# A change to a kernel

A Trainium2 kernel in Tile. Each change is traced through the code before it is run; then its result is given, and at the end why.

## The inputs

From the reference program:

~~~python
kernel_name = 'mk_xattn_seq_d1_seqx_r2_3ba68d'
~~~

The reference program's inputs, by name, type and shape:

~~~text
x: float32 [2, 2048, 512]
ctx_1024: float32 [2, 154, 512]
mask_BxS2_ik0: int32 [2, 154]
L0_xattn_ln0_w: float32 [512]
L0_xattn_ln0_b: float32 [512]
L0_xattn_qkv_w: float32 [1536, 512]
L0_xattn_sa_proj_w: float32 [512, 512]
L0_xattn_ln1_w: float32 [512]
L0_xattn_ln1_b: float32 [512]
L0_xattn_q_w: float32 [512, 512]
L0_xattn_k_w: float32 [512, 512]
L0_xattn_v_w: float32 [512, 512]
L0_xattn_ca_proj_w: float32 [512, 512]
L0_xattn_ln2_w: float32 [512]
L0_xattn_ln2_b: float32 [512]
L0_xattn_fc1_w: float32 [2048, 512]
L0_xattn_fc1_b: float32 [2048]
L0_xattn_fc2_w: float32 [512, 2048]
L0_xattn_fc2_b: float32 [512]
~~~

## The kernel

This version passes the check below. Parts that the changes do not touch are left out, as marked.

~~~python
import itertools
from contextlib import ExitStack
import concourse.bass as bass
import concourse.tile as tile
from concourse import mybir
from concourse._compat import with_exitstack
from concourse.masks import make_identity
F32 = mybir.dt.float32
F32R = mybir.dt.float32r
BF16 = mybir.dt.bfloat16
F16 = mybir.dt.float16
I32 = mybir.dt.int32
AF = mybir.ActivationFunctionType
ALU = mybir.AluOpType
AX = mybir.AxisListType
PSUM = bass.MemoryType.PSUM
P = 128
B, N, DIM = 2, 2048, 512
# ... lines 19 to 24 stand in the diff
BLK = 512
NBLK = N // BLK
TT = BLK // P
BLOCKS = [(b, n) for b in range(B) for n in range(NBLK)]
SCALE = HD ** -0.5
EPS = 1e-5
C1, C2 = 3.0, 11.0 / 128.0
GMAX = 40.0
KROWS = 3 * HD + 1
class Block:
    def __init__(self, ctx, tc, ins, out):
        self.ctx, self.tc, self.nc = ctx, tc, tc.nc
        self.i, self.out = ins, out
        nc = self.nc
        cp = ctx.enter_context(tc.tile_pool(name="const", bufs=1, reuse_waits="tile"))
        self.cp = cp
        self.ident = cp.tile([P, P], F32, name="ident")
        make_identity(nc, self.ident)
        self.nhalf = cp.tile([P, TT], F32, name="nhalf")
# ... lines 44 to 49 left out
    def split_chunk(self, stage, name, w, src, kc, c, n, tag="wst", bufs=None, eng=None,
                    hi_act=False):
        nc = self.nc
        st = stage.tile([P, n], F32, name=f"{name}_st_{kc}_{c}", tag=tag, bufs=bufs)
# ... lines 54 to 65 left out
    def norm(self, wk, xt, tag):
        nc = self.nc
        st = wk.tile([P, TT, 6], F32, f"st{tag}", "lnst")
# ... lines 69 to 80 left out
    def norm_T(self, wk, mm, z, which, tag):
# ... lines 82 to 84 left out
        for kc in range(KC):
# ... lines 86 to 96 left out
            nc.scalar.activation(zf, pt, AF.Identity,
                                 scale=self.lnp[:, 2 * which, kc:kc + 1],
                                 bias=self.lnp[:, 2 * which + 1, kc:kc + 1])
# ... lines 100 to 102 left out
    def split(self, pool, src, shape, tag):
        nc = self.nc
        hi = pool.tile(shape, F32R, name=f"h{tag}", tag="sph")
        lo = pool.tile(shape, F32R, name=f"l{tag}", tag="spl")
        nc.vector.tensor_copy(hi, src)
        nc.gpsimd.tensor_sub(lo, src, hi.bitcast(F32))
        return hi, lo
    def prod(self, pt, stat, mov, kcs=KC, start=True, stop=True):
        nc = self.nc
        k = 0
        for kc in range(kcs):
            for a, b in ((0, 0), (0, 1), (1, 0)):
                nc.tensor.matmul(pt, stat(kc)[a], mov(kc)[b], start=start and k == 0,
                                 stop=stop and k == 3 * kcs - 1)
                k += 1
class Work:
    TAGS = {"xt": 2, "z": 1, "zh": 2, "zl": 2, "g": 4, "gh": 3, "gl": 3}
    def __init__(self, pool, **bufs):
        self.pool, self.bufs = pool, {**self.TAGS, **bufs}
    def tile(self, shape, dtype, name, tag):
        return self.pool.tile(shape, dtype, name=name, tag=tag, bufs=self.bufs.get(tag, 2))
class Later:
    def __init__(self, lag):
        self.lag, self.queue = lag, []
    def add(self, f):
        self.queue.append(f)
        while len(self.queue) > self.lag:
            self.queue.pop(0)()
    def flush(self):
        while self.queue:
            self.queue.pop(0)()
class Fast:
    def __init__(self, ctx, blk):
        self.blk = blk
        tc, nc = blk.tc, blk.nc
        cp = ctx.enter_context(tc.tile_pool(name="fconst", bufs=1, side="right"))
# ... lines 139 to 146 stand in the diff
            for s, c in ((0, C1), (1, C2)):
                nc.gpsimd.memset(self.csq[HD * i:HD * (i + 1), s, i:i + 1], c)
        self.sel = cp.tile([P, 47], F32, name="sel")
        nc.vector.memset(self.sel, 0.0)
        nc.vector.memset(self.sel[:, 15:16], 1.0)
        nc.vector.memset(self.sel[:, 31:32], 1.0)
        self.QS = tc.dram_tile([B, 2, DIM, N], F16, name="QS")
        self.KS = tc.dram_tile([B, 2, DIM, N], F16, name="KS")
        self.G = tc.dram_tile([B, HEADS, N], F16, name="G")
        self.RD = tc.dram_tile([B, HEADS, N], F32, name="RD")
        self.SA = tc.dram_tile([B, HEADS, NBLK, HD, BLK], F32, name="SA")
    def split16(self, pool, pt, scale, n, tag, htag="gh"):
# ... lines 159 to 162 left out
        nc.vector.scalar_tensor_tensor(hl[:, 1, :], pt, scale, hl[:, 0, :], ALU.mult, ALU.subtract)
        nc.gpsimd.tensor_mul(sq, hl[:, 0, :], hl[:, 0, :])
        return hl, sq
    def norms(self, pt, s, sqs):
        for f in range(KC):
            self.blk.nc.tensor.matmul(pt[HD * f:HD * (f + 1), :], self.csq[:, s, :], sqs[f], start=True, stop=True,
                                      tile_position=(0, HD * f))
    def put_norms(self, dst, src):
        for f in range(KC):
            self.blk.nc.sync.dma_start(dst[4 * f:4 * f + 4], src[HD * f:HD * f + 4])
    def project(self, V):
        blk, tc, nc, ins = self.blk, self.blk.tc, self.blk.nc, self.blk.i
        with ExitStack() as es:
            wp = es.enter_context(tc.tile_pool(name="f1w", bufs=1, reuse_waits="tile"))
            sp = es.enter_context(tc.tile_pool(name="f1s", bufs=2, reuse_waits="tile"))
            wk = Work(sp, xt=1, g=3)
            ps = es.enter_context(tc.tile_pool(name="f1p", bufs=6, space=PSUM, reuse_waits="tile"))
            pn = es.enter_context(tc.tile_pool(name="f1n", bufs=1, space=PSUM, reuse_waits="tile"))
            mm = lambda name: ps.tile([P, BLK], F32, name=name, tag="mm")
            blocks = [(b, n) for b in range(B) for n in range(NBLK)]
            zs, xs = {}, {}
            def load(i):
                b, n = blocks[i]
                xs[i] = wk.tile([P, TT, DIM], F32, f"xfa{i}", "xt")
                for tt in range(TT):
                    r = n * BLK + tt * P
                    nc.sync.dma_start(xs[i][:, tt, :], ins["x"][b, r:r + P, :])
            def prep(i):
                zs[i] = blk.norm_T(wk, None if i else mm, blk.norm(wk, xs[i], f"fa{i}"), 0, f"fa{i}")
# ... lines 192 to 200 left out
            for i, (b, n) in enumerate(blocks):
# ... lines 202 to 204 left out
                if n == 0:
                    gq = sp.tile([P, N], F32, name=f"gq{b}", tag="gq", bufs=1)
                    km = sp.tile([P, NBLK + 1], F32, name=f"km{b}", tag="km")
# ... lines 208 to 212 left out
                for s, D in ((0, self.QS), (1, self.KS)):
                    nms.append(pn.tile([P, BLK], F32, name=f"n{t}_{s}", tag=f"n{s}"))
# ... lines 215 to 217 left out
                        pt = ps.tile([P, BLK], F32, name=f"pq{t}_{s}{f}", tag="mm")
# ... lines 219 to 228 left out
                    pt = ps.tile([P, BLK], F32, name=f"pv{t}_{tt}", tag="mm")
# ... lines 230 to 239 left out
                g16 = sp.tile([P, N], F16, name=f"g16{b}", tag="g16", bufs=1)
# ... lines 241 to 247 left out
        self.st[i] = K, Q
# ... lines 249 to 258 left out
    def attend(self, V, at):
        blk, tc, nc = self.blk, self.blk.tc, self.blk.nc
        with ExitStack() as es:
            qp = es.enter_context(tc.tile_pool(name="f2q", bufs=1, reuse_waits="tile"))
            sp = es.enter_context(tc.tile_pool(name="f2s", bufs=2, reuse_waits="tile"))
            pss = es.enter_context(tc.tile_pool(name="f2ps", bufs=2, space=PSUM, reuse_waits="tile"))
            psa = es.enter_context(tc.tile_pool(name="f2pa", bufs=1, space=PSUM, reuse_waits="tile"))
            NK, NQ, GRP, RING = N // P, N // 512, 3, 6
            ring = qp.tile([P, RING * NQ, 512], F32, name="ring")
            self.alloc_operands(qp, 1)
            st, sums = {"rest": []}, []
            LAST = B * HEADS - 1
            def bank(name, i):
                return psa.tile([P, 512], F32, name=name, tag=f"bank{i % 2}")
            def weigh(i, k):
                b, h = divmod(i, HEADS)
                r = slice(h * HD, (h + 1) * HD)
                c = (i * NK + k) % RING * NQ
                pk = ring[:, c:c + NQ, :]
                if k == 0:
                    st["av"] = bank(f"av{i}", i)
                    st["d"] = sp.tile([P, NQ, 512], F32, name=f"acc{i}", tag="acc")
                    st["p"] = sp.tile([P, NQ, 512], F32, name=f"accp{i}", tag="accp", bufs=1)
                    st["pd"] = st["pp"] = None
                av = st["av"]
                for q in range(NQ):
                    nc.tensor.matmul(av[32 * q:32 * q + 32, :], V[b][:, k, r], pk[:, q, :],
                                     start=k == 0, stop=k == NK - 1, tile_position=(0, 32 * q))
                w = "p" if k in (1, 3, 5, 8, 10, 12) else "d"
                e = nc.gpsimd if w == "p" else nc.vector
                if i == LAST and k >= NK - 2:
                    st["rest"].append(pk)
                elif st["p" + w] is None:
                    st["p" + w] = pk
                else:
                    e.tensor_add(st[w], st["p" + w], pk)
                    st["p" + w] = st[w]
                if k == NK - 1:
                    ao = sp.tile([P, 512], F32, name=f"ao{i}", tag="ao", bufs=1)
                    nc.vector.tensor_copy(ao, av)
                    nc.sync.dma_start(self.SA[b, h].rearrange("q d c -> (q d) c"), ao)
                    if i < LAST:
                        nc.vector.tensor_add(st["d"], st["d"], st["p"])
                        sums.append((i, [st["d"]]))
                    else:
                        sums.append((i, [st["d"], st["p"]] + st["rest"]))
            def total():
                i, accs = sums.pop(0)
                b, h = divmod(i, HEADS)
                den = bank(f"den{i}", i)
                for j, acc in enumerate(accs):
                    for q in range(NQ):
                        nc.tensor.matmul(den[32 * q:32 * q + 32, :], self.sel[:, 15 - h:47 - h], acc[:, q, :],
                                         start=j == 0, stop=j == len(accs) - 1, tile_position=(0, 32 * q))
                if h == 0:
                    st["den"] = sp.tile([P, 512], F32, name=f"dens{b}", tag="dens", bufs=1)
                    nc.vector.tensor_copy(st["den"], den)
                    return
                nc.vector.tensor_add(st["den"], st["den"], den)
                if h == HEADS - 1:
                    rd = st["den"]
                    nc.vector.reciprocal(rd, rd)
                    for q in range(NQ):
                        (nc.scalar if b else nc.sync).dma_start(self.RD[b, :, q * 512:(q + 1) * 512],
                                                                rd[32 * q:32 * q + HEADS, :])
# ... lines 324 to 333 left out
            for c in range(B * HEADS * NK * NQ):
# ... lines 335 to 343 left out
                if not group:
                    st["s"] = pss.tile([P, GRP, 512], F32, name=f"s{c}", tag="s")
# ... lines 346 to 354 left out
    def load_sa(self, pool, i):
        nc = self.blk.nc
        b, n = divmod(i, NBLK)
        tok = slice(n * BLK, (n + 1) * BLK)
        sa = pool.tile([P, KC, BLK], F32, name=f"sa3_{i}", tag="sa")
        rd = self.f3r.tile([P, KC, BLK], F32, name=f"rd3_{i}", tag="rd")
        for j in range(4):
            js = slice(j * HD, (j + 1) * HD)
            nc.sync.dma_start(sa[js], self.SA[b, j::4, n].rearrange("f d c -> d f c"))
            nc.sync.dma_start(rd[js], self.RD[b, j::4, tok].rearrange("(o f) t -> o f t", o=1)
                              .to_broadcast([HD, KC, BLK]))
        return sa, rd
    def split_sa(self, i, sa, rd):
        nc, sp = self.blk.nc, self.f3r
        ah = sp.tile([P, KC, BLK], F32R, name=f"ah3_{i}", tag="ah")
        al = sp.tile([P, KC, BLK], F32R, name=f"al3_{i}", tag="al")
        for f in range(KC):
            nc.vector.tensor_mul(sa[:, f, :], sa[:, f, :], rd[:, f, :])
            nc.vector.tensor_copy(ah[:, f, :], sa[:, f, :])
            (nc.vector if f % 2 else nc.gpsimd).tensor_sub(al[:, f, :], sa[:, f, :], ah[:, f, :].bitcast(F32))
        return ah, al
    def query(self, wk, banks, W, x1, A):
# ... lines 377 to 383 stand in the diff
                nc.sync.dma_start(X[i], rows(ins["x"], i))
            def proj(i):
                xt, (ah, al) = X[i], A.pop(i)
                for tt in range(TT):
                    pt = mm(f"pb3_{i}{tt}")
                    blk.prod(pt, lambda kc: (ah[:, kc, tt * P:(tt + 1) * P], al[:, kc, tt * P:(tt + 1) * P]),
                             lambda kc: [a[:, kc, :] for a in W["sa"]])
                    nc.vector.tensor_add(xt[:, tt, :], xt[:, tt, :], pt)
                T[i] = blk.norm(wk, xt, f"q3_{i}")
            def turn(i):
                T[i] = blk.norm_T(wk, mm, T[i], 1, f"q3_{i}")
            def queries(i, mm):
                b, n = BLOCKS[i]
                tok = slice(n * BLK, (n + 1) * BLK)
                zh, zl = T.pop(i)
                nm, sqs = banks.tile(f"n3_{i}", "den"), []
# ... lines 400 to 406 stand in the diff
                    pt = mm(f"pq3_{i}{f}")
                    for k in range(0, KC, 2):
                        blk.prod(pt, lambda kc: [w[:, k + kc, f * P:(f + 1) * P] for w in W["q"]],
                                 lambda kc: (zh[:, k + kc, :], zl[:, k + kc, :]), 2, k == 0, k == 2)
                        if k == 0:
                            yield
                    hl, sq = self.split16(sp, pt, SCALE, BLK, f"q3_{i}_{f}")
                    nc.sync.dma_start(self.QS[b, :, f * P:(f + 1) * P, tok].rearrange("s p t -> p s t"), hl)
                    sqs.append(sq)
                    later.add(close if f == KC - 1 else lambda: None)
                    yield
            later = Later(1)
            n = len(BLOCKS)
            load_x(0)
            A[1] = self.load_sa(sp, 1)
            for i in range(n + 2):
                if i + 1 < n:
                    load_x(i + 1)
                if i + 2 < n:
                    A[i + 2] = self.load_sa(sp, i + 2)
                if i < n:
                    proj(i)
                if i + 1 < n:
                    A[i + 1] = self.split_sa(i + 1, *A[i + 1])
                if i < n:
                    nc.sync.dma_start(rows(x1, i), X.pop(i))
                if i - 2 == n - 1:
                    self.load_q2(wk, 0)
# ... lines 435 to 448 stand in the diff
                if 0 <= i - 1 < n:
                    turn(i - 1)
            later.flush()
# ... lines 452 to 468 stand in the diff
                nc.vector.tensor_scalar_mul(dst, dst, -10000.0)
# ... lines 470 to 475 stand in the diff
            HW = DIM // 2
            sqs = []
            for wn, c in (("k", 0), ("k", 1), ("v", 0), ("v", 1)):
                w = blk.alloc_weight(sp, "fkv", KC, HW)
                for kc in range(KC):
                    blk.split_chunk(sp, f"f{wn}{c}", w, ins[f"{wn}_wT"][:, :, c * HW:(c + 1) * HW], kc, 0, HW,
                                    eng=nc.gpsimd)
                for _ in range(12):
# ... lines 484 to 496 stand in the diff
                    pt = bank[0](f"pk2{f}")[:, :B * S2]
                    blk.prod(pt, lambda kc: [a[:, kc, g * P:(g + 1) * P] for a in w],
                             lambda kc: (ch[:, kc, :], cl[:, kc, :]))
                    hl, sq = self.split16(sp, pt, 1.0, B * S2, f"k2{f}")
                    sqs.append(sq)
                    for i in range(4):
                        for s, o in ((0, 0), (1, 1), (0, 2)):
                            nc.sync.dma_start(K2[o * HD:(o + 1) * HD, 4 * f + i, :],
                                              hl[i * HD:(i + 1) * HD, s, :])
                    yield
            nm = bank[0]("nk2")[:, :B * S2]
# ... lines 508 to 522 stand in the diff
        tok = slice(n * BLK, (n + 1) * BLK)
        for half in range(2):
            hs = slice(half * HEADS // 2, (half + 1) * HEADS // 2)
            fs = slice(half * DIM // 2, (half + 1) * DIM // 2)
            q2 = wk.tile([KROWS, HEADS // 2, BLK], F16, f"q4_{i}{half}", ("zh", "z", "zh")[(2 * i + half) % 3])
            for s, at in ((0, 0), (0, 1), (1, 2)):
                nc.sync.dma_start(q2[at * HD:(at + 1) * HD],
# ... lines 530 to 562 stand in the diff
                r = wk.tile([P, BLK], F32, f"r4_{i}", "g")
                nc.vector.reciprocal(r, den)
                rd = rds.pop(i)
                for j in range(4):
                    nc.sync.dma_start(RD2[i, j], r[32 * j:32 * j + KC, :])
# ... lines 568 to 596 stand in the diff
                if half == 0:
                    pb[0] = banks.tile(f"pb4_{i}{tt}", "mm")
                blk.prod(pb[0], lambda kc: (ah[:, 2 * half + kc, tt * P:(tt + 1) * P],
                                            al[:, 2 * half + kc, tt * P:(tt + 1) * P]),
                         lambda kc: [a[:, 2 * half + kc, :] for a in wc], KC // 2, half == 0, half == 1)
                if half == 1:
                    nc.vector.tensor_add(xt[:, tt, :], xt[:, tt, :], pb[0])
                    if tt == TT - 1:
                        nc.sync.dma_start(rows(x2, i), xt)
            wc = blk.alloc_weight(wp, "fca", KC, DIM)
# ... lines 607 to 634 stand in the diff
                    if (i, f) in at:
                        at[i, f]()
            tail()
            for tt in range(TT):
                for half in range(2):
                    proj(n - 1, tt, half)
    def verdict(self):
        blk, tc, nc = self.blk, self.blk.tc, self.blk.nc
        for b in range(B):
            nc.vector.tensor_reduce(self.fl[:, B + b:B + b + 1], self.nq2[:, b, :], AX.X, ALU.max)
        nc.vector.tensor_add(self.fl[:, B:], self.fl[:, B:], self.km2)
        with tc.tile_pool(name="fv", bufs=1) as cp:
            m = cp.tile([P, 1], F32, name="vm")
            nc.vector.tensor_reduce(m, self.fl, AX.X, ALU.max)
            FD = tc.dram_tile([P, 1], F32, name="FD")
            nc.sync.dma_start(FD, m)
            r = cp.tile([1, P], F32, name="vr")
            nc.sync.dma_start(r, FD.rearrange("h o -> o h"))
            v = cp.tile([1, P], F32, name="vv")
# ... lines 654 to 658 left out
def general_attention(blk, x1, tag):
    tc, nc, ins = blk.tc, blk.nc, blk.i
# ... lines 661 to 663 left out
    with ExitStack() as es:
        vp = es.enter_context(tc.tile_pool(name=f"{tag}v", bufs=1, reuse_waits="tile"))
        V = [vp.tile([P, N // P, DIM], F32, name=f"{tag}V{b}") for b in range(B)]
        with ExitStack() as e1:
            wp = e1.enter_context(tc.tile_pool(name=f"{tag}w1", bufs=1, reuse_waits="tile"))
            sp = e1.enter_context(tc.tile_pool(name=f"{tag}s1", bufs=2, reuse_waits="tile"))
            ps = e1.enter_context(tc.tile_pool(name=f"{tag}p1", bufs=4, space=PSUM, reuse_waits="tile"))
            wh, wl = blk.split_weight(wp, sp, f"{tag}qkv", ins["qkv_wT"], KC, 3 * DIM, 512)
            for b in range(B):
                for n in range(NBLK):
                    t = f"{tag}a{b}_{n}"
                    xt = sp.tile([P, TT, DIM], F32, name=f"x{t}", tag="xt")
                    nc.sync.dma_start(xt, ins["x"][b, n * BLK:(n + 1) * BLK, :].rearrange("(t p) d -> p t d", p=P))
                    mm = lambda name: ps.tile([P, BLK], F32, name=name, tag="mm")
                    zh, zl = blk.norm_T(Work(sp), mm, blk.norm(Work(sp), xt, t), 0, t)
                    for f in range(8):
                        pt = ps.tile([P, BLK], F32, name=f"pq{t}_{f}", tag="mm")
# ... lines 681 to 687 left out
                        pt = ps.tile([P, BLK], F32, name=f"pv{t}_{tt}", tag="mm")
# ... lines 689 to 691 left out
        with ExitStack() as e2:
            qp = e2.enter_context(tc.tile_pool(name=f"{tag}q2", bufs=2, reuse_waits="tile"))
            pss = e2.enter_context(tc.tile_pool(name=f"{tag}ps", bufs=1, space=PSUM, reuse_waits="tile"))
            pst = e2.enter_context(tc.tile_pool(name=f"{tag}pt", bufs=2, space=PSUM, reuse_waits="tile"))
            for b in range(B):
                for h in range(HEADS):
# ... lines 698 to 702 left out
                    ot = qp.tile([P, N // P, HD], F32, name=f"o{t}", tag="o")
# ... lines 704 to 728 left out
    with ExitStack() as es:
        wp = es.enter_context(tc.tile_pool(name=f"{tag}w3", bufs=1, reuse_waits="tile"))
        sp = es.enter_context(tc.tile_pool(name=f"{tag}s3", bufs=1, reuse_waits="tile"))
        ps = es.enter_context(tc.tile_pool(name=f"{tag}p3", bufs=4, space=PSUM, reuse_waits="tile"))
        W = {}
        for n in ("sa", "q", "k", "v", "ca"):
            W[n] = blk.split_weight(wp, sp, f"{tag}{n}", ins[f"{n}_wT"], KC, DIM, 512)
        ch, cl = blk.split_weight(wp, sp, f"{tag}c", ins["ctxT"], KC, B * S2, B * S2)
        K2 = wp.tile([P, KC, B * S2], F32, name=f"{tag}K2")
        for f in range(KC):
            pt = ps.tile([P, B * S2], F32, name=f"{tag}pk{f}", tag="mm")
# ... lines 740 to 742 left out
        V2 = wp.tile([KT2, B, 2, DIM], F32, name=f"{tag}V2")
# ... lines 744 to 746 left out
                pt = ps.tile([KT2, DIM], F32, name=f"{tag}pv{b}{j}", tag="mm")
# ... lines 748 to 750 left out
        mi = wp.tile([P, B * S2], mybir.dt.int32, name=f"{tag}mi")
        nc.sync.dma_start(mi, ins["mask"].rearrange("(o b) s -> o (b s)", o=1).to_broadcast([P, B * S2]))
        bias = wp.tile([P, B, S2], F32, name=f"{tag}bias")
# ... lines 754 to 756 left out
        for b in range(B):
            for n in range(NBLK):
                t = f"{tag}c{b}_{n}"
                xt = sp.tile([P, TT, DIM], F32, name=f"x{t}", tag="xt")
# ... lines 761 to 764 left out
                def add_proj(src, w):
                    aT = sp.tile([P, KC, BLK], F32, name=f"aT{t}{w}", tag="aT")
                    for kc in range(KC):
                        pt = ps.tile([P, BLK], F32, name=f"pa{t}{w}{kc}", tag="mm")
# ... lines 769 to 771 left out
                    ah, al = blk.split(sp, aT, [P, KC, BLK], f"{t}{w}")
                    for tt in range(TT):
                        pt = ps.tile([P, DIM], F32, name=f"pb{t}{w}{tt}", tag="mm")
# ... lines 775 to 779 left out
                mm = lambda name: ps.tile([P, BLK], F32, name=name, tag="mm")
                zh, zl = blk.norm_T(wk, mm, blk.norm(wk, xt, t), 1, t)
                q2 = sp.tile([P, KC, BLK], F32, name=f"q2{t}", tag="q2")
                for f in range(KC):
                    pt = ps.tile([P, BLK], F32, name=f"pq{t}{f}", tag="mm")
# ... lines 785 to 787 left out
                ca = sp.tile([P, TT, DIM], F32, name=f"ca{t}", tag="sa")
                for tt in range(TT):
                    for h in range(HEADS):
                        u = f"{t}_{tt}_{h}"
                        r, f = HD * (h % 4), h // 4
                        s = ps.tile([P, S2], F32, name=f"s{u}", tag="mm")
                        nc.tensor.matmul(s, q2[r:r + HD, f, tt * P:(tt + 1) * P],
                                         K2[r:r + HD, f, b * S2:(b + 1) * S2], start=True, stop=True)
                        sb = sp.tile([P, S2], F32, name=f"sb{u}", tag="sb", bufs=2)
                        nc.vector.tensor_add(sb, s, bias[:, b, :])
                        m = sp.tile([P, 4], F32, name=f"m{u}", tag="m", bufs=2)
                        nc.vector.tensor_reduce(m[:, 0:1], sb, AX.X, ALU.max)
                        nc.vector.tensor_scalar_mul(m[:, 1:2], m[:, 0:1], -1.0)
                        p = sp.tile([P, S2], F32, name=f"p{u}", tag="p", bufs=2)
                        nc.scalar.activation(p, sb, AF.Exp, bias=m[:, 1:2], accum_out=m[:, 2:3])
                        nc.vector.reciprocal(m[:, 3:4], m[:, 2:3])
                        pt = ps.tile([KT2, 2, P], F32, name=f"pp{u}", tag="mm")
                        for j in range(2):
                            nc.tensor.transpose(pt[:, j, :], p[:, j * KT2:(j + 1) * KT2], blk.ident)
                        pT = sp.tile([KT2, 2, P], F32, name=f"pT{u}", tag="pT", bufs=2)
                        nc.scalar.copy(pT, pt)
                        o = ps.tile([P, HD], F32, name=f"o{u}", tag="o", bufs=2)
                        for j in range(2):
                            nc.tensor.matmul(o, pT[:, j, :], V2[:, b, j, h * HD:(h + 1) * HD],
                                             start=j == 0, stop=j == 1)
                        nc.vector.tensor_scalar_mul(ca[:, tt, h * HD:(h + 1) * HD], o, m[:, 3:4])
# ... lines 814 to 824 stand in the diff
def rows(a, i):
    b, n = BLOCKS[i]
    return a[b, n * BLK:(n + 1) * BLK, :].rearrange("(t p) d -> p t d", p=P)
class Mlp:
    def __init__(self, blk, wk, early, mm, banks, x, tag):
        self.blk, self.wk, self.mm, self.banks, self.x, self.tag = blk, wk, mm, banks, x, tag
        nc, ins = blk.nc, blk.i
        self.early, self.late = early, None
        self.W, self.T = {}, {}
    def weight(self, pool, j, c):
        blk, t = self.blk, f"{self.tag}w{j}{c}"
        src = blk.i["fc1_wT"][:, :, c * DIM:(c + 1) * DIM] if j == 1 else blk.i["fc2_wT"][:, 4 * c:4 * c + 4, :]
        self.W[j, c] = w = blk.alloc_weight(pool, t, KC, DIM)
        for kc in range(KC):
            blk.split_chunk(self.wk.pool, t, w, src, kc, 0, DIM, "g", 4, blk.nc.gpsimd if j == 1 else None)
    def begin(self):
        blk = self.blk
# ... lines 842 to 846 left out
        blk.nc.sync.dma_start(self.b2, blk.i["fc2_b"].to_broadcast([P, DIM]))
    def load(self, i):
        self.T[i] = xt = self.wk.tile([P, TT, DIM], F32, f"x{self.tag}5_{i}", "xt")
        self.blk.nc.sync.dma_start(xt, rows(self.x, i))
    def prep(self, i):
        xt, t = self.T[i], f"{self.tag}5_{i}"
        z = self.blk.norm(self.wk, xt, t)
        self.T[i] = (xt, self.blk.norm_T(self.wk, None if i > 1 else self.mm, z, 2, t))
        for tt in range(TT):
            self.blk.nc.gpsimd.tensor_add(xt[:, tt, :], xt[:, tt, :], self.b2)
    def steps(self):
        blk, wk, nc, out = self.blk, self.wk, self.blk.nc, self.blk.out
        later = Later(2)
        for i in range(len(BLOCKS)):
            t = f"{self.tag}5_{i}"
            xt, (zh, zl) = self.T.pop(i)
            ot = [self.banks.tile(f"o{t}_{tt}", "s") for tt in range(TT)]
            for f in range(NFT):
                c, fc = divmod(f, 4)
                if i == 0 and fc == 2 and c < 3:
                    self.weight(self.late, 1, c + 1)
                    self.weight(self.late, 2, c + 1)
                w1, w2 = self.W[1, c], self.W[2, c]
                if f == 4 and i + 1 < len(BLOCKS):
                    self.load(i + 1)
                if f == 8 and i + 1 < len(BLOCKS):
                    self.prep(i + 1)
                pt = self.mm(f"ph{t}_{f}")
                blk.prod(pt, lambda kc: [w[:, kc, fc * P:(fc + 1) * P] for w in w1],
                         lambda kc: (zh[:, kc, :], zl[:, kc, :]))
                g = wk.tile([P, BLK], F32, f"g{t}_{f}", "g")
                nc.scalar.activation(g, pt, AF.Gelu, bias=self.b1[:, f:f + 1])
                gh = wk.tile([P, BLK], F32R, f"gh{t}_{f}", "gh")
                gl = wk.tile([P, BLK], F32R, f"gl{t}_{f}", "gl")
                nc.vector.tensor_copy(gh, g)
                nc.vector.tensor_sub(gl, g, gh.bitcast(F32))
                def second(f=f, fc=fc, w2=w2, gh=gh, gl=gl, ot=ot):
                    for tt in range(TT):
# ... lines 885 to 898 left out
def block_kernel(ctx: ExitStack, tc: tile.TileContext, ins, out):
    blk = Block(ctx, tc, ins, out)
    nc = tc.nc
    x1 = tc.dram_tile([B, N, DIM], F32, name="x1")
    x2 = tc.dram_tile([B, N, DIM], F32, name="x2")
    with ExitStack() as left, ExitStack() as right:
        fast = Fast(right, blk)
        pool = lambda es, name, side=None: es.enter_context(
            tc.tile_pool(name=name, bufs=1, side=side, reuse_waits="tile"))
        W = {}
        with ExitStack() as v1, ExitStack() as v0:
            V = [pool(es, f"fv{b}", side).tile([P, N // P, DIM], F32, name=f"V{b}")
                 for b, es, side in ((0, v0, "right"), (1, v1, None))]
            fast.st = {}
            fast.alloc_operands(pool(v1, "f2o"), 0)
            fast.project(V)
            later_w = ExitStack()
            ctx_steps = []
            def weights(bank):
# ... lines 918 to 924 stand in the diff
                        W[n] = blk.split_weight(wp, st, f"f{n}", blk.i[f"{n}_wT"], KC, DIM, DIM, eng=nc.gpsimd)
            now = [None]
            def context(bank):
                now[0] = bank
                if not ctx_steps:
                    ctx_steps.append(fast.context(now))
                next(ctx_steps[0], None)
            def early(bank):
                now[0] = bank
                for _ in ctx_steps[0]:
                    pass
                fast.f3r = pool(later_w, "f3r", "right")
                A[0] = fast.split_sa(0, *fast.load_sa(fast.f3r, 0))
            A = {}
            at = {(HEADS, 4): weights, (2 * HEADS - 6, 0): early}
            for k in range(80):
                at[HEADS + 2 + k // 10, 6 + k % 10] = context
            fast.attend(V, at)
        wk = Work(pool(left, "work"))
        banks = Banks(left.enter_context(tc.tile_pool(name="banks", bufs=1, space=PSUM, reuse_waits="tile")))
        fast.q2 = {}
        first = fast.query(wk, banks, W, x1, A)
        later_w.close()
        m = Mlp(blk, wk, pool(left, "f5w"), banks.cycle("mm"), banks, x2, "f")
        steps = m.steps()
        last = len(BLOCKS) - 1
# ... lines 951 to 958 stand in the diff
        for _ in steps:
            pass
    ok = tc.nc.values_load(fast.ok, min_val=0, max_val=1)
    with tc.If(ok < 1):
        x3 = tc.dram_tile([B, N, DIM], F32, name="x3")
        general_attention(blk, x3, "g")
        with ExitStack() as es:
            pool = lambda name, **k: es.enter_context(tc.tile_pool(name=name, bufs=1, **k))
            banks = Banks(pool("gbanks", space=PSUM))
            m = Mlp(blk, Work(pool("gwork")), pool("g5w"), banks.cycle("mm", "av", "mm", "den"), banks, x3, "g")
            m.begin()
            m.load(0)
            m.prep(0)
            m.late = pool("g6w")
            for _ in m.steps():
                pass
def kernel(**inputs):
# ... lines 976 to 1004 left out
    ins = {n: nc.dram_tensor(f"in_{n}", a.shape, mybir.dt.from_np(a.dtype), kind="ExternalInput").ap()
# ... lines 1006 to 1011 left out
~~~

## The check

Each version is built for the chip and then run in the instruction-level simulator with its race detector on. The run must end, and the outputs must be finite and agree with the reference within bounds. A version can fail by a data race, a semaphore race, a deadlock, NaN or inf, wrong values, a read of memory that it has not written, or a refusal by the build. The simulator fills memory that was never written with NaN and refuses most reads of bytes that still belong to an earlier tile. Tile gives a tile its slot at its first write; tiles of one tag take their slots in the order in which the code first writes them, while other ready work may be reordered; a deadlock over slots is found when the kernel is built.

## Change 1, to the kernel above

~~~diff
--- before.py
+++ after.py
@@ -19,6 +19,7 @@
 HEADS, HD = 16, 32
 S2 = 154
 KT2 = S2 // 2
+REST = S2 - 32
 HIDDEN = 4 * DIM
 KC = DIM // P
 NFT = HIDDEN // P
@@ -139,8 +140,7 @@
         self.fl = cp.tile([P, 2 * B], F32, name="fl")
         self.nq2 = cp.tile([P, B, NBLK], F32, name="nq2")
         self.km2 = cp.tile([P, B], F32, name="km2")
-        self.bias = cp.tile([KT2, B, 2], F32, name="mbias")
-        self.hbias = cp.tile([KT2, B, HEADS, 2], F32, name="hbias")
+        self.bias = cp.tile([P, B, 2], F32, name="mbias")
         self.csq = cp.tile([P, 2, HD], BF16, name="csq")
         nc.vector.memset(self.csq, 0.0)
         for i in range(4):
@@ -377,7 +377,7 @@
         blk, tc, nc, ins = self.blk, self.blk.tc, self.blk.nc, self.blk.i
         with ExitStack() as es:
             sp = es.enter_context(tc.tile_pool(name="f3s", bufs=2, reuse_waits="tile"))
-            mm = banks.cycle("s", "mm", "s", "av", "s", "mm", "s")
+            mm = banks.cycle("s", "mm", "s", "s", "av", "s", "mm")
             T, X = {}, {}
             def load_x(i):
                 X[i] = wk.tile([P, TT, DIM], F32, f"x3_{i}", "xt")
@@ -400,7 +400,7 @@
                 def close():
                     self.norms(nm, 0, sqs)
                     g16 = sp.tile([P, BLK], F16, name=f"g3_{i}", tag="g16")
-                    nc.vector.tensor_scalar_mul(g16, nm, -1.0)
+                    nc.vector.tensor_scalar(g16, nm, self.km2[:, b:b + 1], -1.0, ALU.add, ALU.mult)
                     nc.vector.tensor_reduce(self.nq2[:, b, n:n + 1], nm, AX.X, ALU.max)
                     self.put_norms(self.G[b, :, tok], g16)
                 for f in range(KC):
@@ -435,14 +435,13 @@
                     parts = queries(i - 2, banks.cycle("mm", "av"))
                     for _ in range(4):
                         next(parts)
-                    p3 = wk.tile([P, TT, DIM], F32, "p3_first", "xt")
-                    tags = itertools.chain("g g g g gl gl gl gh".split())
-                    alloc = lambda name: (p3[:KT2, j, :] if name.endswith("2") else
-                                          wk.tile([P, BLK], F32, name, next(tags))[:KT2])
-                    first = []
-                    for j in range(4):
-                        first.append(self.scores(banks, alloc, 0, 0, j))
+                    p01 = wk.tile([P, 2, 2, BLK], F32, "p4_first", "xt")
+                    p2 = wk.tile([P, BLK], F32, "p4_rest", "g")
+                    first, steps = self.scores(banks, lambda name, k: p01[:, k] if k < 2 else p2, 0, 0)
+                    for step in steps:
+                        step()
                         next(parts, None)
+                    next(parts, None)
                 elif 0 <= i - 2:
                     for _ in queries(i - 2, mm):
                         pass
@@ -452,17 +451,20 @@
             return first
     def context(self, bank):
         blk, tc, nc, ins = self.blk, self.blk.tc, self.blk.nc, self.blk.i
-        K2, V2, km, bias = self.K2, self.V2, self.km2, self.bias
+        K2, V2, Vt, km, bias = self.K2, self.V2, self.Vt, self.km2, self.bias
         nc.gpsimd.memset(K2[3 * HD:], 1.0)
+        nc.gpsimd.memset(Vt, 0.0)
         with ExitStack() as e1:
             sp = e1.enter_context(tc.tile_pool(name="f3i", bufs=1, side="right", reuse_waits="tile"))
-            mi = sp.tile([KT2, B, S2], I32, name="mi")
+            mi = sp.tile([P, B, S2], I32, name="mi")
             nc.sync.dma_start(mi.rearrange("p b s -> p (b s)"),
-                              ins["mask"].rearrange("(o b) s -> o (b s)", o=1).to_broadcast([KT2, B * S2]))
-            mk = sp.tile([KT2, B, 2], I32, name="mk")
-            nc.sync.dma_start(mk, ins["mask"].rearrange("b (j p) -> p b j", p=KT2))
-            mf = sp.tile([KT2, B, S2], F32, name="mf")
-            mx = sp.tile([KT2, B], F32, name="mx")
+                              ins["mask"].rearrange("(o b) s -> o (b s)", o=1).to_broadcast([P, B * S2]))
+            mk = sp.tile([P, B, 2], I32, name="mk")
+            nc.sync.dma_start(mk[:, :, 0], ins["mask"][:, :P].rearrange("b p -> p b"))
+            for j in range(4):
+                nc.sync.dma_start(mk[HD * j:HD * (j + 1), :, 1], ins["mask"][:, REST:].rearrange("b p -> p b"))
+            mf = sp.tile([P, B, S2], F32, name="mf")
+            mx = sp.tile([P, B], F32, name="mx")
             for dst, src in ((mf, mi), (bias, mk)):
                 nc.vector.tensor_copy(dst, src)
                 nc.vector.tensor_scalar(dst, dst, -1.0, 1.0, ALU.mult, ALU.add)
@@ -470,6 +472,8 @@
             nc.vector.tensor_reduce(mx, mf, AX.X, ALU.max)
             for b in range(B):
                 nc.vector.tensor_scalar_sub(bias[:, b, :], bias[:, b, :], mx[:, b:b + 1])
+            for j in range(4):
+                nc.gpsimd.memset(bias[HD * j:HD * j + P - REST, :, 1], -30000.0)
             ch, cl = blk.split_weight(sp, sp, "fc", ins["ctxT"], KC, B * S2, B * S2)
             for _ in range(3):
                 yield
@@ -484,13 +488,21 @@
                     yield
                 if wn == "v":
                     for b in range(B):
-                        for j in range(2):
-                            o = b * S2 + j * KT2
-                            pt = bank[0](f"pv2{b}{j}{c}")[:KT2, :HW]
-                            blk.prod(pt, lambda kc: (ch[:, kc, o:o + KT2], cl[:, kc, o:o + KT2]),
-                                     lambda kc: [a[:, kc, :] for a in w])
-                            nc.vector.tensor_copy(V2[:, b, j, c * HW:(c + 1) * HW], pt)
-                            yield
+                        o = b * S2
+                        pt = bank[0](f"pv2{b}{c}")[:, :HW]
+                        blk.prod(pt, lambda kc: (ch[:, kc, o:o + P], cl[:, kc, o:o + P]),
+                                 lambda kc: [a[:, kc, :] for a in w])
+                        nc.vector.tensor_copy(V2[:, b, c * HW:(c + 1) * HW], pt)
+                        yield
+                        o += REST
+                        pt = bank[0](f"pvt{b}{c}")[:HD, :HW]
+                        blk.prod(pt, lambda kc: (ch[:, kc, o:o + HD], cl[:, kc, o:o + HD]),
+                                 lambda kc: [a[:, kc, :] for a in w])
+                        for j in range(4):
+                            js = slice(HD * j, HD * (j + 1))
+                            nc.vector.tensor_copy(Vt[js, b, 2 * c:2 * c + 2, js],
+                                                  pt.rearrange("p (f c) -> p f c", c=P)[:, :, js])
+                        yield
                     continue
                 for g in range(KC // 2):
                     f = c * KC // 2 + g
@@ -508,15 +520,6 @@
             self.norms(nm, 1, sqs)
             for b in range(B):
                 nc.vector.tensor_reduce(km[:, b:b + 1], nm[:, b * S2:(b + 1) * S2], AX.X, ALU.max)
-            KD = tc.dram_tile([B, HEADS], F32, name="KD")
-            self.put_norms(KD.rearrange("b h -> h b"), km)
-            kb = sp.tile([KT2, B, HEADS], F32, name="kb")
-            nc.sync.dma_start(kb.rearrange("p b h -> p (b h)"),
-                              KD.rearrange("(o b) h -> o (b h)", o=1).to_broadcast([KT2, B * HEADS]))
-            for b in range(B):
-                for j in range(2):
-                    nc.vector.tensor_scalar(self.hbias[:, b, :, j], kb[:, b, :], -1.0, bias[:, b, j:j + 1],
-                                            ALU.mult, ALU.add)
     def load_q2(self, wk, i):
         nc = self.blk.nc
         b, n = BLOCKS[i]
@@ -530,33 +533,42 @@
                                   self.QS[b, s, fs, tok].rearrange("(h d) t -> d h t", d=HD))
             nc.sync.dma_start(q2[3 * HD:], self.G[b, hs, tok].rearrange("(o h) t -> o h t", o=1))
             self.q2[i, half] = q2
-    def scores(self, banks, alloc, i, f, j):
-        nc, b, h = self.blk.nc, BLOCKS[i][0], 4 * f + j
-        u = f"4_{i}_{h}"
-        p = [alloc(f"p{u}{k}") for k in range(3)]
-        for k in range(2):
-            o = b * S2 + k * KT2
-            s = banks.tile(f"s{u}{k}", "s")[:KT2]
-            nc.tensor.matmul(s, self.K2[:, h, o:o + KT2], self.q2[i, f // 2][:, h % 8, :], start=True, stop=True)
-            nc.scalar.activation(p[k], s, AF.Exp, bias=self.hbias[:, b, h, k:k + 1])
-        (nc.vector if j % 2 else nc.gpsimd).tensor_add(p[2], p[0], p[1])
-        return p
+    def scores(self, banks, alloc, i, f):
+        nc, b = self.blk.nc, BLOCKS[i][0]
+        u = f"4_{i}{f}"
+        q2 = self.q2[i, f // 2]
+        p = [alloc(f"p{u}{k}", k) for k in range(3)]
+        def first(k):
+            s = banks.pair(f"s{u}{k}")
+            for j in range(2):
+                h = 4 * f + 2 * k + j
+                nc.tensor.matmul(s[:, j, :], self.K2[:, h, b * S2:b * S2 + P], q2[:, h % 8, :], start=True, stop=True)
+            nc.scalar.activation(p[k], s, AF.Exp, bias=self.bias[:, b, 0:1])
+        def rest():
+            s = banks.tile(f"st{u}", "mm")
+            for j in range(4):
+                h = 4 * f + j
+                nc.tensor.matmul(s[HD * j:HD * (j + 1), :], self.K2[:, h, b * S2 + REST:(b + 1) * S2], q2[:, h % 8, :],
+                                 start=True, stop=True, tile_position=(0, HD * j))
+            nc.scalar.activation(p[2], s, AF.Exp, bias=self.bias[:, b, 1:2])
+        return p, [lambda: first(0), lambda: first(1), rest]
     def cross(self, wk, banks, x1, x2, first, at, tail):
         blk, tc, nc, ins = self.blk, self.blk.tc, self.blk.nc, self.blk.i
-        K2, V2, bias = self.K2, self.V2, self.bias
+        V2, Vt = self.V2, self.Vt
         RD2 = tc.dram_tile([B * NBLK, 4, KC, BLK], F32, name="RD2")
         with ExitStack() as es:
             wp = es.enter_context(tc.tile_pool(name="f4w", bufs=1, side="right", reuse_waits="tile"))
             sp = es.enter_context(tc.tile_pool(name="f4s", bufs=1, side="right", reuse_waits="tile"))
-            A, rds = {}, {}
-            def scores(i, f, j):
-                return self.scores(banks, lambda name: sp.tile([KT2, BLK], F32, name=name, tag="p", bufs=21), i, f, j)
+            A, rds, cas = {}, {}, {}
+            def alloc(name, k):
+                shape = [P, 2, BLK] if k < 2 else [P, BLK]
+                return sp.tile(shape, F32, name=name, tag=f"p{k // 2}", bufs=6 if k < 2 else 3)
             def total(i, f, pp):
                 if f == 0:
-                    A[i] = banks.tile(f"den4_{i}", "den"), []
-                den, cas = A[i]
+                    A[i] = banks.tile(f"den4_{i}", "den")
+                den = A[i]
                 for j in range(4):
-                    nc.tensor.matmul(den[HD * j:HD * (j + 1), :], self.sel[:KT2, 15 - f:47 - f], pp[j][2],
+                    nc.tensor.matmul(den[HD * j:HD * (j + 1), :], self.sel[:, 15 - f:47 - f], pp[j // 2][:, j % 2, :],
                                      start=f == 0, stop=f == KC - 1, tile_position=(0, HD * j))
                 if f < KC - 1:
                     return
@@ -568,29 +580,36 @@
                 for j in range(4):
                     nc.sync.dma_start(rd[j * HD:(j + 1) * HD], RD2[i, j].rearrange("(o f) t -> o f t", o=1)
                                       .to_broadcast([HD, KC, BLK]))
-                A[i] = rd, cas
+                A[i] = rd
             def weigh(i, f, pp, k):
                 b, n = BLOCKS[i]
                 if k == 0:
+                    if f == 0:
+                        cas[i] = []
                     av[0] = banks.tile(f"av4_{i}{f}", "av")
-                for j in range(4):
-                    h = 4 * f + j
-                    nc.tensor.matmul(av[0][HD * j:HD * (j + 1), :], V2[:, b, k, h * HD:(h + 1) * HD],
-                                     pp[j][k], start=k == 0, stop=k == 1, tile_position=(0, HD * j))
-                if k == 1:
-                    ca = wk.tile([P, BLK], F32, f"ca4_{i}{f}", ("gh", "gl")[f % 2])
-                    nc.vector.tensor_copy(ca, av[0])
-                    A[i][1].append(ca)
+                    for j in range(4):
+                        h = 4 * f + j
+                        js = slice(HD * j, HD * (j + 1))
+                        nc.tensor.matmul(av[0][js], V2[:, b, h * HD:(h + 1) * HD], pp[j // 2][:, j % 2, :],
+                                         start=True, stop=False, tile_position=(0, HD * j))
+                    for j in range(4):
+                        js, p = slice(HD * j, HD * (j + 1)), pp[j // 2]
+                        (nc.vector if j % 2 else nc.gpsimd).tensor_add(p[js, j % 2, :], p[js, j % 2, :], pp[2][js])
+                    return
+                nc.tensor.matmul(av[0], Vt[:, b, f, :], pp[2], start=False, stop=True)
+                ca = wk.tile([P, BLK], F32, f"ca4_{i}{f}", ("gh", "gl")[f % 2])
+                nc.vector.tensor_copy(ca, av[0])
+                cas[i].append(ca)
             def normal(i):
-                rd, cas = A.pop(i)
+                rd, ca = A.pop(i), cas.pop(i)
                 ah = wk.tile([P, KC, BLK], F32R, f"ah4_{i}", "zl")
                 al = sp.tile([P, KC, BLK], F32R, name=f"al4_{i}", tag="al")
                 xt = sp.tile([P, TT, DIM], F32, name=f"x4_{i}", tag="x4")
                 nc.sync.dma_start(xt, rows(x1, i))
                 for f in range(KC):
-                    nc.vector.tensor_mul(cas[f], cas[f], rd[:, f, :])
-                    nc.vector.tensor_copy(ah[:, f, :], cas[f])
-                    nc.gpsimd.tensor_sub(al[:, f, :], cas[f], ah[:, f, :].bitcast(F32))
+                    nc.vector.tensor_mul(ca[f], ca[f], rd[:, f, :])
+                    nc.vector.tensor_copy(ah[:, f, :], ca[f])
+                    nc.gpsimd.tensor_sub(al[:, f, :], ca[f], ah[:, f, :].bitcast(F32))
                 X[i] = ah, al, xt
             def proj(i, tt, half):
                 ah, al, xt = X[i]
@@ -607,28 +626,31 @@
             for kc in range(KC):
                 blk.split_chunk(wk.pool, "fca", wc, ins["ca_wT"], kc, 0, DIM, "g", 4)
             n = len(BLOCKS)
-            X, av, pb, prev = {}, [None], [None], None
+            X, av, pb, groups = {}, [None], [None], [None, None]
             for i in range(n + 1):
-                for f in range(KC if i < n else 2):
+                for f in range(KC if i < n else 3):
                     slots = [[] for _ in range(4)]
+                    old, prev = groups
                     if prev:
-                        slots[0].append(lambda a=prev: total(*a))
-                        slots[1].append(lambda a=prev: weigh(*a, 0))
-                        slots[2].append(lambda a=prev: weigh(*a, 1))
-                    for k, tt, j, half in ((i - 1, 0, 2, 0), (i - 1, 0, 3, 1), (i - 1, 1, 0, 0), (i - 1, 1, 3, 1),
-                                           (i - 2, 2, 0, 0), (i - 2, 2, 3, 1), (i - 2, 3, 0, 0), (i - 2, 3, 1, 1)):
-                        if f == (tt + 2) % KC and k >= 0:
-                            slots[j].append(lambda a=(k, tt, half): proj(*a))
-                    pp = []
+                        slots[0].append(lambda a=prev: weigh(*a, 0))
+                        slots[1].append(lambda a=prev: weigh(*a, 1))
+                    if old:
+                        slots[2].append(lambda a=old: total(*a))
+                    for tt in range(TT):
+                        k = i - (1 if tt == 0 else 2)
+                        if f == (tt + 3) % KC and k >= 0:
+                            slots[1].append(lambda a=(k, tt, 0): proj(*a))
+                            slots[3].append(lambda a=(k, tt, 1): proj(*a))
+                    pp, steps = None, []
+                    if i < n:
+                        pp, steps = self.scores(banks, alloc, i, f) if i or f else (first, [])
                     for j in range(4):
-                        if i < n:
-                            pp.append(scores(i, f, j) if i or f else first[j])
-                        for p in slots[j]:
+                        for p in steps[j:j + 1] + slots[j]:
                             p()
-                    prev = (i, f, pp) if i < n else None
-                    if f == 1 and i > 0:
+                    groups = [prev, (i, f, pp) if i < n else None]
+                    if f == 2 and i > 0:
                         normal(i - 1)
-                    if f == 1 and i < n:
+                    if f == 2 and i < n:
                         rds[i] = wk.tile([P, KC, BLK], F32, f"rd4_{i}", "xt")
                     if f == 1 and i + 1 < n:
                         self.load_q2(wk, i + 1)
@@ -814,11 +836,20 @@
                 add_proj(ca, "ca")
                 nc.sync.dma_start(rows(x1), xt)
 class Banks:
-    TAGS = {"s": 4, "mm": 2, "av": 1, "den": 1}
+    TAGS = {"mm": 2, "av": 1, "den": 1}
     def __init__(self, pool):
-        self.pool = pool
+        self.pool, self.half = pool, None
+    def pair(self, name):
+        return self.pool.tile([P, 2, BLK], F32, name=name, tag="s", bufs=2)
     def tile(self, name, tag):
-        return self.pool.tile([P, BLK], F32, name=name, tag=tag, bufs=self.TAGS[tag])
+        if tag != "s":
+            return self.pool.tile([P, BLK], F32, name=name, tag=tag, bufs=self.TAGS[tag])
+        if self.half is None:
+            pair = self.pair(name)
+            self.half = pair[:, 1, :]
+            return pair[:, 0, :]
+        half, self.half = self.half, None
+        return half
     def cycle(self, *tags):
         turn = itertools.cycle(tags)
         return lambda name: self.tile(name, next(turn))
@@ -918,7 +949,8 @@
                 v0.close()
                 kp = pool(right, "fk2", "right")
                 fast.K2 = kp.tile([KROWS, HEADS, B * S2], F16, name="K2st")
-                fast.V2 = kp.tile([KT2, B, 2, DIM], F32, name="V2")
+                fast.V2 = kp.tile([P, B, DIM], F32, name="V2")
+                fast.Vt = kp.tile([P, B, KC, P], F32, name="Vt")
                 wp = pool(later_w, "f3w", "right")
                 with tc.tile_pool(name="f3t", bufs=2, side="right", reuse_waits="tile") as st:
                     for n in ("sa", "q"):
@@ -951,8 +983,8 @@
         def tail():
             for _ in range(2):
                 next(steps)
-        fast.cross(wk, banks, x1, x2, first, {(last - 2, 2): m.begin, (last, 1): lambda: m.load(0),
-                                       (last, 2): lambda: m.prep(0)}, tail)
+        fast.cross(wk, banks, x1, x2, first, {(last - 2, 2): m.begin, (last, 2): lambda: m.load(0),
+                                       (last, 3): lambda: m.prep(0)}, tail)
         fast.verdict()
         right.close()
         m.late, m.mm = pool(left, "f6w"), banks.cycle("mm", "av", "mm", "den")
~~~

### Trace

1. Hunks in order.
 - REST = 154 − 32 = 122.
 - `self.bias` becomes [128, 2, 2]; `hbias` goes.
 - The query bank cycle is reordered.
 - `g16` now subtracts `km2` too.
 - The first cross group moves to `p4_first` (tag "xt") and `p4_rest` (tag "g").
 - `context` builds a 128-key V2, a block-diagonal `Vt` and new mask layouts; the KD round trip goes.
 - `scores` works on two-bank pairs plus a "mm" bank.
 - `cross` runs weigh one group later and total two groups later.
 - `Banks` makes tag "s" two [P, 2, BLK] tiles, handed out as halves through `self.half`.
 - V2 and Vt change shape; the `at` keys shift by one.

2. Key split. The first 128 keys are 0..127 and the rest tile holds keys 122..153, so 122..127 appear twice. `memset(bias[HD * j:HD * j + P - REST, :, 1], -30000.0)` covers rows 32j..32j+5, which are those six duplicates. exp of about −30000 is 0. Column 1 is loaded from `ins["mask"][:, REST:]`, 32 wide, into each quadrant. `mk` is written whole: column 0 on 128 rows, column 1 by four 32-row DMAs. The weights are counted once.

3. Does dropping `hbias` lose −km? `g16 = (nm + km2) * -1` has rows 32f+i for head 4f+i. `km2` comes from `self.norms(nm, 1, sqs)`, the same row layout, and is reduced per batch. K2 row 96 is 1.0, so the shift enters the matmul. An fp16 rounding of it is constant over the keys of one query and cancels in the softmax. `context` is drained in `early`, before `query`. This holds.

4. Vt is zeroed by GpSimd, then diagonal blocks are copied: `Vt[js, b, 2 * c:2 * c + 2, js]` from `pt` viewed as 2 × 128 columns. For c = 0 these are f = 0, 1; for c = 1, f = 2, 3. However, `pt` is [:HD, :HW], so VectorE reads partitions 0..31 and writes 32j..32j+31, a quadrant-aligned shift from PSUM with one input. The Trainium skill's VectorE page restricts two SBUF inputs in different quadrants; here there is one tensor input, in PSUM. No fault is found.

5. PSUM accumulation in weigh. Four matmuls with start=True each cover one quadrant of the av bank; then `matmul(av[0], Vt..., start=False, stop=True)` covers all four. The PSUM page of the Trainium skill says first_mm clears bank × written quadrants, so the four do not clear each other, and all bits are set before the final add. Sound. The in-place adds `p[js, j % 2, :] += pp[2][js]` precede total, and the av matmuls reading p come before them in the code. Total then sums 128 rows: the js rows carry the rest's exponentials for head j. For head j, p[js, j%2] gets only its own 32 rest rows. Right.

6. Lifetimes in cross. At (i+1, 2), normal(i) runs after weigh(i+1, 1) has asked for its `ca`. Live then: gh holds ca(i,0), ca(i,2), ca(i+1,0), three; gl holds ca(i,1), ca(i,3), ca(i+1,1), three. Both tags have three buffers, so they just fit. total(i, 3) runs at (i+1, 1); `rds[i]` was made at (i, 2). den for i+1 starts at (i+1, 2), after the reciprocal. At i = n, three trips give weigh at 0, total at 1, normal at 2. Closed. p tags: three groups × 2 pairs = 6, matching bufs=6.

7. `p4_first` is 2·2·512 floats, equal to an "xt" tile. `p4_rest` occupies one of four "g" slots until weigh(0, 0), which does not need the fourth `fca` chunk; wc is needed only by proj for i ≥ 1. No cycle.

8. Banks. `tile(…, "s")` creates a pair on the first draw and returns its second half on the next. Two pairs fill four banks; with mm 2, av 1, den 1 the total is eight. Question: does each user draw "s" an even number of times? The state `self.half` lives on the `Banks` object, which is shared by query, cross and the fast Mlp.

9. Count query's draws from `banks.cycle("s", "mm", "s", "s", "av", "s", "mm")`, n = 8. proj: 4 per block, 32. turn: norm_T loops `for kc in range(KC)`, with `pt` given its own scale per kc; the allocation line is left out, but one [P, BLK] bank per kc gives 4 per block, 32. queries: `elif 0 <= i - 2` covers i = 2..8, seven blocks of 4, 28; the eighth block uses its own cycle("mm", "av"). nm uses "den". Sum 92 = 13·7 + 1.

10. Thirteen cycles give 52 "s" draws; draw 92 is position 0, "s" again. That makes 53, odd. The last draw, in turn(7), opens a pair X and returns X[:, 0]; X[:, 1] stays in `self.half`.

11. Who takes X[:, 1]? cross calls only `banks.pair`, `"mm"`, `"av"` and `"den"`, never `tile(…, "s")`. m.prep(0) uses cycle("mm"). X therefore stays live through cross, since its later accessor is still to come. One "s" slot remains; first(0) and first(1) can take turns in it, as each is freed by its Exp. Slow, but not stuck there.

12. Next user: the first `next(steps)` in tail. `ot = [self.banks.tile(f"o{t}_{tt}", "s") for tt in range(TT)]` gives ot[0] = X[:, 1], ot[1] and ot[2] = pair Y, ot[3] = pair Z[:, 0]. Three pairs, two slots.

13. Is the third pair able to wait? The ot tiles are made once per block outside `for f in range(NFT)`, and `second` runs per f over all tt; its body is left out, but it captures gh, gl, w2 and ot, the shape of accumulation over 16 f. Z's first write (f = 0, tt = 3) needs X or Y released. X is released after ot[0]'s last access, which follows f = 15. gh of f = 0 is read for tt = 3 and cannot be released before Z has a slot; the same goes for f = 1 and f = 2. Tag "gh" has three buffers, so gh of f = 3 gets no slot, f = 15 is never reached, and X never frees. A cycle: Z → X → gh(15) → gh(3) → gh(0) → Z. Reordering ready work does not break it, as each edge is a slot or data dependence.

14. The fallback Mlp has its own `Banks`, with four draws per block, and does not inherit the leftover.

15. Weighing: the mask, Vt, km, PSUM and lifetime changes hold up. The odd leftover half makes the fast Mlp's four accumulators span three pairs where two exist, and the slot cycle is expected on every schedule, so the build should report a deadlock. The doubt lies in the unseen allocation in norm_T and the unseen body of `second`.

Verdict before the run: it deadlocks (chance of passing: 10 in 100).

### Result

The version deadlocked.

~~~text
DeadlockException: Deadlock detected!
Tile xf5_2_14352 (needed by I-14353, InstDMACopy from kernel.py::881) is waiting for a slot of tag 'xt' of pool 'work' (bufs=2); all of that tag's slots are held by xf5_0_13296, xf5_1_13715.
Tile of5_0_3_13495 (needed by I-13681, InstMatmult from kernel.py::116) is waiting for a slot of tag 's' of pool 'banks' (bufs=2); all of that tag's slots are held by of5_0_1_13494, ptq3_7_3_11495.
Tile ghf5_0_3_13699 (needed by I-13701, InstTensorCopy from kernel.py::912) is waiting for a slot of tag 'gh' of pool 'work' (bufs=3); all of that tag's slots are held by ghf5_0_0_13511, ghf5_0_1_13530, ghf5_0_2_13668.
Tile ptf5_1_3_13924 (needed by I-13925, InstMatmult from kernel.py::96) is waiting for a slot of tag 'av' of pool 'banks' (bufs=1); all of that tag's slots are held by phf5_0_7_13846.
Tile phf5_0_9_13968 (needed by I-13969, InstMatmult from kernel.py::116) is waiting for a slot of tag 'den' of pool 'banks' (bufs=1); all of that tag's slots are held by ptf5_1_1_13906.
Tile gf5_0_7_13859 (needed by I-13860, InstActivation from kernel.py::909) is waiting for a slot of tag 'g' of pool 'work' (bufs=4); all of that tag's slots are held by gf5_0_3_13697, gf5_0_4_13730, gf5_0_5_13761, gf5_0_6_13828.
Tile phf5_0_8_13937 (needed by I-13938, InstMatmult from kernel.py::116) is waiting for a slot of tag 'mm' of pool 'banks' (bufs=2); all of that tag's slots are held by ptf5_1_0_13897, ptf5_1_2_13915.
If the tiles on a line above must be live at the same time, raise bufs= for their tag or give some of them another tag.
  line 1040, in kernel: with tile.TileContext(nc, schedule_with_timeline_sim=True) as tc:
~~~

## Trying a fix

Steps 10 to 13 found it. `ptq3_7_3_11495` is step 10's X, still held by its leftover half; `of5_0_1_13494` is step 12's Y, and `of5_0_3_13495` is Z. Tag "gh" is full, as step 13 says. `Banks.pair` should discard a stale half.

~~~diff
--- before.py
+++ after.py
@@ -841,4 +841,5 @@
         self.pool, self.half = pool, None
     def pair(self, name):
+        self.half = None
         return self.pool.tile([P, 2, BLK], F32, name=name, tag="s", bufs=2)
     def tile(self, name, tag):
~~~

The first score pair now drops X's unused half, so X frees after the read of `ptq3_7_3`. The four fast accumulators then open two fresh pairs and fill both slots exactly. `tile` sets `half` after calling `pair`, so ordinary halves survive. Bank totals are unchanged. The remaining risks are that block 1's accumulators wait for whole pairs of block 0, and wrong values or races that the build never reached. Chance of passing: 83 in 100.

The patched version passed the check.

The run confirms that discarding the stale half lets X go and that four accumulators fit two pairs, in the simulator only; the patched version was not run on a chip. The patch cures the fault for the check and keeps all of change 1. It gives up one unused bank of X. The fallback Mlp draws four halves per block, so it leaves none over. The count behind X still rests on `norm_T`'s left-out allocation.

## Why change 1 failed

A slot of tag "s" comes back only after the last access to either half of its pair. That rule follows from `pair` allocating one `[P, 2, BLK]` tile, with `self.half` lending its second bank to whichever phase draws next. Before change 1, "s" had four separate one-bank tiles, so an odd count left nothing behind and each accumulator waited for a single bank.

On a chip. The build stops while the instructions are being ordered, so no program exists and nothing reaches a chip.

The trace in hindsight. Steps 9 to 13 decided it and hold: the odd draw, the leftover half and the cycle through `gh`. Step 9 rested on the left-out allocation in `norm_T`, and step 13 on the left-out body of `second`; the message bears out both, by the holder from `turn(7)` and the three held `gh` tiles. The pass of the patched version, in which `pair` alone differs, supports the mask, `Vt`, `km2`, PSUM and lifetime checks of steps 2 to 7 in the simulator. No second fault showed. Step 1 is wrong in two details that decide nothing: of the three `at` keys handed to `cross`, only the two with `last` move by one, while `(last - 2, 2)` stays, and `Vt` is a new tile, not a reshaped one.

To carry over. When a change makes a shared allocator hand out halves of one tile, count the draws of every user and check that no half is left over for a later long-lived user whose tiles need all the slots of that tag.
